# A change to a kernel

A Trainium2 kernel in raw Bass. Each change is traced through the code before it is run; then its result is given, and at the end why.

## The kernel

This version passes the check below. Parts that the changes do not touch are left out, as marked.

~~~python
from contextlib import ExitStack
import concourse.bass as bass
from concourse import mybir
ALU = mybir.AluOpType
ACT = mybir.ActivationFunctionType
AX = mybir.AxisListType
F32 = mybir.dt.float32
BF16 = mybir.dt.bfloat16
F16 = mybir.dt.float16
F32R = mybir.dt.float32r
I32 = mybir.dt.int32
P = 128
# ... lines 13 to 15 left out
W = 5
PT = 125
C = 5
SLOTS = C * W
# ... lines 20 to 28 left out
UNIT = 8
GROUP = 4
UNITS = P // UNIT
# ... lines 32 to 38 left out
SUM_GROUPS = ((0, 1), (2, 3), (4,))
# ... lines 40 to 42 left out
SLOT = 256
# ... lines 44 to 65 left out
def tiles_holding(blocks):
    given, per_block, worst = STAGE_AT[-2], 2 * PT * W, 0
    for far in range(EXPERTS + 1):
        behind = max(0, C - 1 - blocks)
        more = min(per_block * behind, PT * W * behind * far)
        for rows in range(0, min(per_block, PT * W * far) * blocks + 1):
            ahead = min(given, (rows + more) // SLOT) if behind else rows // SLOT
            worst = max(worst, ahead + (per_block * blocks - rows + (EXPERTS - far) * (SLOT - 1)) // SLOT)
# ... lines 74 to 93 left out
def gps_layer(nc, x, src, dst, gnn_w1, gnn_b1, gnn_w2, gnn_b2, w_qkv, mem_kv, w_out, b_out, g_out,
              g_pre, router_w, moe_w1, moe_b1, moe_w2, moe_b2, out):
    ctx = ExitStack()
    with ctx:
# ... lines 98 to 232 left out
            counts = sb("counts", [P, BUFFERS, P, KEYS], F16, st)
# ... lines 234 to 264 left out
            before = sb("before", [P, P], BF16, st)
# ... lines 266 to 376 left out
        counts_ok = sem("counts_ok")
# ... lines 378 to 474 left out
        def _(sp):
# ... lines 476 to 519 left out
            for k in range(SPILLED):
                sp.wait_ge(counts_ok, UNITS * (k + 1))
                sp.dma_start(kept[k], counts[:, k % BUFFERS].rearrange("p s j -> p (s j)")).then_inc(kept_ok[k], 16)
                clear(len(ZERO_PIECES) - SPILLED + k)
            sp.wait_ge(built, 2 * UNITS * CH)
# ... lines 525 to 624 left out
        FIRST = 11
# ... lines 626 to 628 left out
        def _(v):
# ... lines 630 to 774 left out
            def hot_unit(slot, unit):
                pairs = UNIT // PAIR
                column = P * FIRST_ORDER[unit // UNITS] + UNIT * (unit % UNITS)
                val = places[:, column // PAIR:column // PAIR + pairs].rearrange("p g w s -> p (g w) s")
                v.tensor_tensor(hot[:, slot].rearrange("p g w n s -> p (g w) n s"), iota_j[:, :, :].unsqueeze(1).to_broadcast([P, 2 * pairs, P, PAIR]),
                                val.unsqueeze(2).to_broadcast([P, 2 * pairs, P, PAIR]), ALU.is_equal).then_inc(hot_ready, 1)
            qv = qkv[0:PT, :, 0:HID].rearrange("p n (h d) -> p n h d", h=HEADS)
            qr = qred[0:PT, :].rearrange("p (n h) -> p n h", h=HEADS)
            QUERY_PARTS = ((0, 13), (13, SLOTS))
            def query_part(part):
                sl = slice(*QUERY_PARTS[part])
                n = QUERY_PARTS[part][1] - QUERY_PARTS[part][0]
                return qv[:, sl], qr[:, sl], qr[:, sl].unsqueeze(3).to_broadcast([PT, n, HEADS, HEAD_DIM])
            def query_start(part):
                q, r, rb = query_part(part)
                st.did(v.tensor_reduce(r, q, AX.X, ALU.max))
                st.wait()
                v.tensor_tensor(q, q, rb, ALU.subtract).then_inc(q_sub, 1)
            def query_end(part):
                q, r, rb = query_part(part)
                v.wait_ge(q_exp, part + 1)
                st.did(v.tensor_reduce(r, q, AX.X, ALU.add))
                st.wait()
                st.did(v.reciprocal(r, r))
                st.wait()
                v.tensor_tensor(q, q, rb, ALU.mult).then_inc(q_done, 1)
            def block_done(c):
                v.wait_ge(projected_h_ok, W * c + W)
                h = hs[0:PT, W * c:W * c + W, :]
                st.wait()
                v.tensor_tensor(h, h, node_scale[0:PT, W * c:W * c + W].unsqueeze(2).to_broadcast([PT, W, HID]), ALU.mult).then_inc(hs_ok, 1)
            def start_acc(c):
                for n in range(W * c, W * c + W):
                    v.scalar_tensor_tensor(acc[0:PT, n, :], acc[0:PT, n, :], acc_scale[0:PT, 0, n:n + 1], b2_all[0:PT, :],
                                           ALU.mult, ALU.add).then_inc(acc_scaled, 1)
            def take_mix(g):
                n0, tiles = TILE_GROUPS[g]
                for t in range(0, tiles, 2):
                    pair, width = (n0 + t) // 2, min(2, tiles - t)
                    v.wait_ge(attended, pair + 1)
                    v.tensor_tensor(mix[0:PT, n0 + t:n0 + t + width, :], mix_bank(pair)[0:PT, 0:DIM * width].rearrange("p (t f) -> p t f", f=DIM),
                                    bout_all[0:PT, :].unsqueeze(1).to_broadcast([PT, width, DIM]), ALU.add).then_inc(attended_ok, 1)
            def add_mix(g):
                n0, tiles = TILE_GROUPS[g]
                now = slice(n0, n0 + tiles)
                v.wait_ge(attended_norm_ok, g + 1)
                st.did(v.tensor_scalar(small[0:PT, 3, now], small[0:PT, 3, now], 1e-12, 1.0 / DIM ** 0.5, ALU.max, ALU.mult))
                st.wait()
                st.did(v.reciprocal(mnorm[0:PT, now], small[0:PT, 3, now]))
                st.wait()
                for n in range(n0, n0 + tiles):
                    v.scalar_tensor_tensor(mix[0:PT, n, :], mix[0:PT, n, :], mnorm[0:PT, n:n + 1], gout_all[0:PT, :], ALU.mult, ALU.mult).then_inc(mix_scaled, 1)
                for n in range(n0, n0 + tiles):
                    v.wait_ge(mix_scaled, n + 1)
                    v.scalar_tensor_tensor(acc[0:PT, n, :], acc[0:PT, n, :], acc_scale[0:PT, 1, n:n + 1], mix[0:PT, n, :],
                                           ALU.add, ALU.add).then_inc(acc_mixed, 1)
            def hs_low(layer, c, n):
                v.wait_ge(hs_high_ok, n + 1)
                now = slice(W * c, W * c + W)
                v.scalar_tensor_tensor(hs2[0:PT, now, 1, :], hs[0:PT, now, :], scale[0:PT, 0, layer:layer + 1],
                                       hs2[0:PT, now, 0, :], ALU.mult, ALU.subtract).then_inc(hs_low_ok, 1)
            v.wait_ge(q_used, 4)
            for n in range(FIRST - 1, SLOTS):
                unit = n - FIRST + 1
                if unit:
                    node_low(n)
                if unit >= 2:
                    v.wait_ge(built, 2 * unit - 2)
                hot_unit(unit % 2, unit)
                if unit == 1:
                    v.wait_ge(degree_root_ok, 1)
                    v.reciprocal(dinv[0:PT, :], small[0:PT, 1, :]).then_inc(dinv_ok, 1)
                    scale_of_nodes(0)
                    node_var(1)
                if unit == 2:
                    node_rstd(1)
                    block_done(0)
                if unit == 3:
                    node_norm(1)
                    scale_of_nodes(1)
                    v.tensor_scalar(acc_scale[0:PT, 0, :], rstd[0:PT, :], 1.0, None, ALU.add).then_inc(acc_scale_ok, 1)
# ... lines 856 to 873 stand in the diff
                v.memset(memvT[:, P:P + 1], 1.0).then_inc(mem_ok, 1)
                v.memset(qkv[0:PT, :, QKV:QKV + 1], 1.0).then_inc(mem_ok, 1)
                v.tensor_reduce(kmax[0:PT, :], keys.rearrange("p n f -> p f n"), AX.X, ALU.max).then_inc(kmax_ok, 1)
            def key_spread():
                v.wait_ge(kmax_in, 1)
                st.did(v.tensor_reduce(kmax_col[:, 0:1], psC[:, 512:512 + PT], AX.X, ALU.max))
                v.tensor_copy(memvT[:, 0:P], psC[0:MEM, 896:896 + P]).then_inc(mem_ok, 1)
                st.did(v.tensor_copy(memkT[:], psC[0:MEM, 768:768 + P]))
                st.wait()
                st.did(v.tensor_tensor(kmax_col[:, 0:1], kmax_col[:, 0:1], kmax_col[:, 1:2], ALU.max))
                st.wait()
                v.tensor_scalar(kmax_mat[:], ident[:], 0.0, kmax_col[:, 0:1], ALU.mult, ALU.add).then_inc(kmax_mat_ok, 1)
            def key_start():
                keys = qkv[0:PT, :, HID:2 * HID]
                v.wait_ge(kmax_spread, 1)
                v.tensor_tensor(keys, keys, psC[0:PT, 640:640 + HID].unsqueeze(1).to_broadcast([PT, SLOTS, HID]), ALU.subtract).then_inc(k_sub, 1)
                v.tensor_tensor(memkT[:], memkT[:], psC[0:MEM, 640:640 + HID], ALU.subtract).then_inc(k_sub, 1)
                st.did(v.memset(ctx_m[:], 0.0))
            def context_heads():
                v.wait_ge(context_in, 1)
                st.did(v.tensor_copy(ctx_sb[:], psA[:, 0:P + 1]))
                st.wait()
                st.did(v.reciprocal(zinv[:], ctx_sb[:, P:P + 1]))
                st.wait()
                for h in range(HEADS):
                    s = slice(h * HEAD_DIM, (h + 1) * HEAD_DIM)
                    v.tensor_scalar(ctx_m[s, s], ctx_sb[s, s], zinv[s, :], HEAD_DIM ** -0.5, ALU.mult, ALU.mult).then_inc(context_ok, 1)
            def context_take():
                v.wait_ge(context_turned, 1)
                v.tensor_copy(ctxT[:], psA[:, 512:512 + P]).then_inc(context_turned_ok, 1)
            def wmix_take():
                v.wait_ge(wmix_in, 1)
                v.tensor_copy(wmix[:], psD[:, 0:DIM]).then_inc(wmix_ok, 1)
                v.wait_ge(in_late, 32)
            next_hot(UNITS + 2)
            next_hot(UNITS + 3)
            v.nop().then_inc(merge_used, 1)
            v.nop().then_inc(hs_ok, 1)
            v.wait_ge(projected_h_ok, SLOTS)
            st.wait()
            def sums_add(nth, g):
                v.wait_ge(sums_out, SG * nth + g + 1)
                to = sum_place(nth, g).rearrange("p (d f) -> p d f", f=HID)
                v.tensor_tensor(to, sum_parts(g)[:, :, 0, :], to, ALU.add).then_inc(sums_added, 1)
            def sums_low(chunk, nth, g):
                v.wait_ge(sums_high_ok, SG * nth + g + 1)
                v.scalar_tensor_tensor(sum_part(1, chunk, g), sum_place(nth, g), 1.0 / P, sum_part(0, chunk, g),
                                       ALU.mult, ALU.subtract).then_inc(sums_low_ok, 1)
            def new_hs(n):
                c = BLOCK_ORDER[n]
                post_v = post[0:PT, :].rearrange("p (d f) -> p d f", d=W)
                block = slice(W * c, W * c + W)
                dv = dinv[0:PT, block].unsqueeze(2).to_broadcast([PT, W, HID])
                v.wait_ge(hs_ok, n + (C + 1))
                v.wait_ge(merged, n + 1)
                v.scalar_tensor_tensor(post_v, (psD, psA)[n % 2][0:PT, 0:W * HID].rearrange("p (d f) -> p d f", d=W), scale[0:PT, 1, 0:1],
                                       hs[0:PT, block, :], ALU.mult, ALU.add).then_inc(merge_used, 1)
                v.wait_ge(merge_used, n + 2)
                st.did(v.tensor_tensor(post_v, post_v, dv, ALU.mult))
                st.wait()
                st.did(v.tensor_tensor(post_v, post_v, b1_all[0:PT, :].unsqueeze(1).to_broadcast([PT, W, HID]), ALU.add))
                st.wait()
                v.scalar_tensor_tensor(hs[0:PT, block, :], post_v, 0.0, dv, ALU.max, ALU.mult).then_inc(hs_ok, 1)
            due = {UNITS // 2 - 1: 0, UNITS - 3: 1}
            for i in range(CH - 1):
                k = FIRST_ORDER[i]
                for r in range(UNITS):
                    unit = UNITS * (i + 1) + 2 + r
                    if UNITS + 4 <= unit < UNITS * CH:
                        v.wait_ge(built, 2 * unit - 2)
                        hot_unit(unit % 2, unit)
                    if r in due:
                        g = due[r]
                        if g:
                            sums_low(k, i, g - 1)
                        elif i:
                            sums_low(FIRST_ORDER[i - 1], i - 1, SG - 1)
                        sums_add(i, g)
                sums_low(k, i, SG - 2)
                sums_add(i, SG - 1)
# ... lines 954 to 964 left out
            for n in range(2):
                hs_low(1, BLOCK_ORDER[n], C + n)
            key_spread()
            new_hs(4)
            for n in range(2, C):
                hs_low(1, BLOCK_ORDER[n], C + n)
# ... lines 971 to 1294 left out
        def _(pe):
# ... lines 1296 to 1367 left out
            def build(g, j, slot, ps):
                if j % 2 == 0:
                    pe.wait_ge(hot_ready, g // 2 + 1)
                    if g >= 4:
                        pe.wait_ge(counts_ok, g // 2 - 1)
# ... lines 1373 to 1379 left out
            for n in range(SLOTS):
# ... lines 1381 to 1387 left out
                if n >= FIRST:
                    for j in range(2):
                        g = 2 * (n - FIRST) + j
                        build(g, j, (n - FIRST) % 2, (psA, psD)[(n - FIRST) % 2])
            for unit in range(SLOTS - FIRST, UNITS):
                for j in range(2):
                    build(2 * unit + j, j, unit % 2, (psA, psD)[unit % 2])
            pe.wait_ge(projected_h_ok, SLOTS)
            pe.wait_ge(projected_qkv_ok, SLOTS)
            pe.wait_ge(node_low_ok, SLOTS)
            def key_tops():
                pe.wait_ge(kmax_ok, 1)
                pe.wait_ge(scale_ok, 1)
                pe.transpose(psC[:, 512:512 + PT], kmax[0:PT, :], ident[0:PT, 0:PT])
                pe.transpose(psC[0:MEM, 768:768 + P], mem_k[:], ident[:, :])
                pe.transpose(psC[0:MEM, 896:896 + P], mem_v[:], ident[:, :]).then_inc(kmax_in, 1)
            def key_top_spread():
                pe.wait_ge(kmax_mat_ok, 1)
                pe.matmul(psC[:, 640:640 + P], kmax_mat[:], ident[:, :], start=True, stop=True).then_inc(kmax_spread, 1)
            def context():
                pe.wait_ge(merge_used, C)
                pe.wait_ge(mem_ok, 3)
                pe.wait_ge(k_exp, 1)
                for n in range(SLOTS):
                    pe.matmul(psA[:, 0:P + 1], qkv[0:PT, n, HID:2 * HID], qkv[0:PT, n, 2 * HID:3 * HID + 1], start=(n == 0), stop=False)
                pe.wait_ge(mem_exp, 1)
                pe.matmul(psA[:, 0:P + 1], memkT[:], memvT[:], start=False, stop=True).then_inc(context_in, 1)
            def context_turn():
                pe.wait_ge(context_ok, HEADS)
                pe.transpose(psA[:, 512:512 + P], ctx_m[:], ident[:, :]).then_inc(context_turned, 1)
            def mix_weights():
                pe.wait_ge(context_turned_ok, 1)
                pe.wait_ge(in_late, 32)
                pe.wait_ge(merge_used, C + 1)
                pe.matmul(psD[:, 0:DIM], ctxT[:], wout[:], start=True, stop=True).then_inc(wmix_in, 1)
            def q_transposes(g):
                if g == 0:
                    pe.wait_ge(q_done, 2)
                    pe.wait_ge(k_exp, 1)
                    pe.wait_ge(k_sub, 2)
                if g >= 2:
                    pe.wait_ge(q_transposed_ok, g - 1)
                n0, tiles = TILE_GROUPS[g]
                for t in range(tiles):
                    m = pe.transpose((psC, psD)[g % 2][:, 512 + PT * t:512 + PT * t + PT], qkv[0:PT, n0 + t, 0:HID], ident[0:PT, 0:PT])
                m.then_inc(q_transposed, 1)
            def attend(g):
                n0, tiles = TILE_GROUPS[g]
                if g == 0:
                    pe.wait_ge(wmix_ok, 1)
                pe.wait_ge(q_transposed_ok, g + 1)
                for t in range(tiles):
                    pair = (n0 + t) // 2
                    if t % 2 == 0 and pair >= 3:
                        pe.wait_ge(attended_ok, pair - 2)
                    m = pe.matmul(mix_bank(pair)[0:PT, DIM * (t % 2):DIM * (t % 2) + DIM], qT[:, g % 2, PT * t:PT * t + PT], wmix[:], start=True, stop=True)
                    if t % 2 == 1 or t == tiles - 1:
                        m.then_inc(attended, 1)
            SUM_LIST = [(g, a, d) for g, ds in enumerate(SUM_GROUPS) for a in range(SLOTS) for d in ds]
            BY_BLOCK = [(g, W * c + m, d) for c in BLOCK_ORDER for g, ds in enumerate(SUM_GROUPS) for m in range(W) for d in ds]
            def add_sum(buf, order, i, nth):
                g, a, d = order[i]
                first, last = all(o[0] != g for o in order[:i]), all(o[0] != g for o in order[i + 1:])
                if first and nth:
                    pe.wait_ge(sums_added, SG * (nth - 1) + g + 1)
                if nth == 0 and i < 2 * SLOTS and i % (2 * W) == 0:
                    pe.wait_ge(hs_low_ok, a // W + 1)
                if nth == CH and i % SLOTS == 0:
                    pe.wait_ge(hs_low_ok, C + i // SLOTS + 1)
                m = pe.matmul(sum_bank(g, d), counts5[0:PT, buf, a, d, :], hs2[0:PT, a, :, :].rearrange("p q f -> p (q f)"),
                              start=first, stop=last, skip_group_check=True)
                if last:
                    m.then_inc(summed, 1)
            def merge(n):
                c, ps = BLOCK_ORDER[n], (psD, psA)[n % 2]
                pe.wait_ge(merge_used, max(n, 1))
                pe.wait_ge(sums_low_ok, SG * (FIRST_ORDER.index(chunks_of(c)[0]) + 1))
                for lo, hi in ((0, 512), (512, W * HID)):
                    for k in chunks_of(c):
                        for part in range(2):
                            m = pe.matmul(ps[0:PT, lo:hi], sel[:, k, PT * c:PT * c + PT], part2[:, part, k, lo:hi],
                                          start=(k == chunks_of(c)[0] and part == 0), stop=(k == chunks_of(c)[-1] and part == 1))
# ... lines 1470 to 1485 stand in the diff
                    add_sum(k % BUFFERS, SUM_LIST, i, k)
            pe.wait_ge(counts_ok, UNITS * CH)
            merge(0)
            merge(1)
            for i in range(2 * SLOTS):
                add_sum((CH - 1) % BUFFERS, SUM_LIST, i, CH - 1)
            merge(2)
            merge(3)
            for i in range(2 * SLOTS, len(SUM_LIST)):
                add_sum((CH - 1) % BUFFERS, SUM_LIST, i, CH - 1)
            key_tops()
            merge(4)
            key_top_spread()
            def second_sums(i, lo, hi):
                if i >= BUFFERS and lo == 0:
                    pe.wait_ge(kept_ok[FIRST_ORDER.index(SECOND_ORDER[i])], 32)
                for n in range(lo, hi):
                    add_sum(i % BUFFERS, SUM_LIST if i else BY_BLOCK, n, CH + i)
            def merge_transposed(c):
                pe.wait_ge(sums_low_ok, SG * (CH + SECOND_ORDER.index(chunks_of(c)[-1]) + 1))
                if c:
                    pe.wait_ge(second_sums_ok, 2 * c)
                for d in range(W):
                    o = psD[:, PT * d:PT * d + PT] if d < 4 else psD[:, 512:512 + PT]
                    if d == 4 and c:
                        pe.wait_ge(second_ok, W * (c - 1) + 1)
                    for part in range(2):
                        pe.matmul(o, hs2[0:PT, W * c + d, part, :], diag[0:PT, 0:PT], start=part == 0, stop=False)
                    for k in chunks_of(c):
                        for part in range(2):
                            m = pe.matmul(o, part2[:, part, k, HID * d:HID * d + HID], sel[:, k, PT * c:PT * c + PT],
                                          start=False, stop=(k == chunks_of(c)[-1] and part == 1))
                m.then_inc(merged, 1)
            def times_w2(c):
                pe.wait_ge(second_sums_ok, 2 * c + 2)
                if c:
                    pe.wait_ge(second_ok, W * c)
                    pe.wait_ge(token_full_ok, 3 * c)
                for d in NODE_ORDER:
                    m = pe.matmul(w2_out(c, d), aggT[:, d, 0:PT], w2g[:], start=True, stop=True)
                m.then_inc(second_in, 1)
            def token_transposes(c, js):
                if js[0] == 0:
                    pe.wait_ge(tok_ok, W * (c + 1))
                    if c:
                        pe.wait_ge(token_full_ok, 3 * c)
                        pe.wait_ge(members_ok, c)
                    if c == C - 2:
                        pe.wait_ge(total_used, 1)
                for j in js:
                    if c == C - 1:
                        o = psD[:, P * (j % 8):P * (j % 8) + PT]
                    else:
                        o = psA[:, P * j:P * j + PT] if j < 8 else psC[:, 512 + P * (j - 8):512 + P * (j - 8) + PT]
                    m = pe.transpose(o, rows[0:PT, c, j % W, P * (j // W):P * (j // W) + P], ident[0:PT, 0:PT])
                m.then_inc(tok_transposed, 1)
            def logits(c):
                pe.wait_ge(token_full_ok, 3 * c + 3)
                if c:
                    pe.wait_ge(members_ok, c)
                for d in range(W):
                    for k in range(2):
                        m = pe.matmul(logits_of(c)[:, EXPERTS * d:EXPERTS * d + EXPERTS], tokT[:, k, PT * d:PT * d + PT], wr[:, k, :], start=(k == 0), stop=(k == 1))
                m.then_inc(logit_in, 1)
            def ranks(c):
                pe.wait_ge(member_ok, c + 1)
                pe.matmul(ranks_of(c), before[0:PT, 0:PT], member[0:PT, :, :].rearrange("p n e -> p (n e)"), start=True, stop=False, skip_group_check=True)
                if c:
                    pe.wait_ge(members_ok, c)
                    pe.matmul(ranks_of(c).rearrange("p (n e) -> p n e", e=EXPERTS), all_ones[0:PT, 0:PT], passed[0:PT, c].unsqueeze(1).to_broadcast([PT, W, EXPERTS]),
                              start=False, stop=False, skip_group_check=True)
                for d in range(W - 1):
                    m = pe.matmul(ranks_of(c)[:, EXPERTS * (d + 1):].rearrange("p (n e) -> p n e", e=EXPERTS), all_ones[0:PT, 0:PT],
                                  member[0:PT, d:d + 1, :].to_broadcast([PT, W - 1 - d, EXPERTS]), start=False, stop=d == W - 2, skip_group_check=True)
                m.then_inc(rank_in, 1)
            def totals(s):
                pe.wait_ge(members_ok, STAGE_BLOCKS[s])
                if s:
                    pe.wait_ge(total_used, s)
                counted = passed[0:PT, 1:C + 1].rearrange("p c e -> p (c e)") if s == STAGES - 1 else passed[0:PT, STAGE_BLOCKS[s]]
# ... lines 1566 to 1687 left out
                            for k in range(2):
                                m = pe.matmul(o, (h_hi, h_lo)[a][:, t % 2, k, P * q:P * q + P],
                                              (w2_hi, w2_lo)[b][:, bass.ds(e, 1), k, :].rearrange("p a f -> p (a f)"), start=(i == 0 and k == 0), stop=(i == 2 and k == 1))
                        m.then_inc(down, 1)
                if t == 0:
                    token_transposes(4, range(8))
        @block.scalar
        def _(act):
            sa = Steps(act, scalar_done)
            act.wait_ge(range_ok, 1)
            for c in range(TCH):
                if c == TCH - 1:
                    act.wait_ge(in_wcat, IN_WCAT)
                    act.wait_ge(mean_of_ok, 1)
                    for k in range(2):
                        act.activation(mean_of[:, 1 + k, :], mean_of[:, 0, :], ACT.Copy, scale=gpre[:, k:k + 1]).then_inc(mean_of_ok, 1)
                act.activation(dist[:, c, :], iota_s[:], ACT.Abs, bias=t_sum[:, c:c + 1], scale=2.0).then_inc(dist_ok, 1)
            def node_high(n):
                act.wait_ge(node_transposed, n + 1)
                if n >= 2:
                    act.wait_ge(projected, n - 1)
                act.copy(nodeT_hi[:, n % 2], psB[:, 512 * (n % 2):512 * (n % 2) + 256].rearrange("p (k q) -> p k q", k=2)[:, :, 0:PT]).then_inc(node_high_ok, 1)
            def node_std(part):
                now = slice(*NORM_PARTS[part])
                act.wait_ge(var_ok, part + 1)
                act.activation(small[0:PT, 3, now], small[0:PT, 2, now], ACT.Sqrt).then_inc(std_ok, 1)
            def node_root(part):
                now = slice(*NORM_PARTS[part])
                act.wait_ge(xn_square_ok, part + 1)
                act.activation(xnorm[0:PT, now], xnorm[0:PT, now], ACT.Sqrt).then_inc(std_ok, 1)
            act.wait_ge(wcat_ok, 3)
            act.copy(wcat_hi[:], wcat[:]).then_inc(wcat_high_ok, 1)
            act.activation(w_abs[:], wcat[:, :, 0:HID], ACT.Abs).then_inc(w_abs_ok, 1)
            QUERY_PARTS = ((0, 13), (13, SLOTS))
            def q_exponential(part):
                sl = slice(*QUERY_PARTS[part])
                act.wait_ge(q_sub, part + 1)
                act.activation(qkv[0:PT, sl, 0:HID], qkv[0:PT, sl, 0:HID], ACT.Exp).then_inc(q_exp, 1)
            def k_exponential():
                act.wait_ge(k_sub, 1)
                act.activation(qkv[0:PT, :, HID:2 * HID], qkv[0:PT, :, HID:2 * HID], ACT.Exp).then_inc(k_exp, 1)
                act.wait_ge(k_sub, 2)
                act.activation(memkT[:], memkT[:], ACT.Exp).then_inc(mem_exp, 1)
            def take_counts(unit):
                k, u = unit // UNITS, unit % UNITS
                if u == 0 and k >= BUFFERS:
                    act.wait_ge(summed, SG * (k - BUFFERS + 1))
                    act.wait_ge(kept_ok[k - BUFFERS], 16)
                act.wait_ge(built, 2 * unit + 2)
                act.copy(counts[:, k % BUFFERS, UNIT * u:UNIT * u + UNIT, :].rearrange("p (h s) j -> p h (s j)", h=2),
                         (psA, psD)[unit % 2][:, :].rearrange("p (h x) -> p h x", h=2)[:, :, 0:GROUP * KEYS]).then_inc(counts_ok, 1)
            def hs_high(layer, c):
                now = slice(W * c, W * c + W)
                act.activation(hs2[0:PT, now, 0, :], hs[0:PT, now, :], ACT.Copy,
                               scale=scale[0:PT, 0, layer:layer + 1]).then_inc(hs_high_ok, 1)
            def first_high(c):
                act.wait_ge(hs_ok, c + 1)
                if c == 0:
                    act.wait_ge(scale_ok, 1)
                hs_high(0, c)
            node_high(0)
            node_high(1)
            node_std(0)
            node_root(0)
            for n in range(SLOTS):
                if 2 <= n + 1 < SLOTS:
                    node_high(n + 1)
                act.wait_ge(projected, n + 1)
                act.copy(hs[0:PT, n, :], psC[0:PT, 512 * (n % 2):512 * (n % 2) + HID]).then_inc(projected_h_ok, 1)
                for part, (n0, n1) in enumerate(NORM_PARTS):
                    if n == n0:
                        act.wait_ge(xnorm_ok, part + 1)
                act.activation(qkv[0:PT, n, 0:QKV], psC[0:PT, 512 * (n % 2) + HID:512 * (n % 2) + 512], ACT.Copy,
                               scale=xnorm[0:PT, n:n + 1]).then_inc(projected_qkv_ok, 1)
                if n == FIRST - 1:
                    act.wait_ge(degree_ok, 1)
                    act.activation(small[0:PT, 1, :], small[0:PT, 0, :], ACT.Sqrt).then_inc(degree_root_ok, 1)
                if n >= FIRST:
                    take_counts(n - FIRST)
                if n == FIRST:
# ... lines 1768 to 1779 stand in the diff
            def q_copy(g):
                tiles = TILE_GROUPS[g][1]
                act.wait_ge(q_transposed, g + 1)
                if g >= 2:
                    act.wait_ge(attended, (TILE_GROUPS[g - 1][0] + 1) // 2)
                act.copy(qT[:, g % 2, 0:PT * tiles], (psC, psD)[g % 2][:, 512:512 + PT * tiles]).then_inc(q_transposed_ok, 1)
            def squares(g):
                n0, tiles = TILE_GROUPS[g]
                for n in range(n0, n0 + tiles):
                    act.wait_ge(attended_ok, n // 2 + 1)
                    sa.did(act.activation(square[0:PT, n - n0, :], mix[0:PT, n, :], ACT.Square, accum_out=small[0:PT, 2, n:n + 1]))
                sa.wait()
                act.activation(small[0:PT, 3, n0:n0 + tiles], small[0:PT, 2, n0:n0 + tiles], ACT.Sqrt).then_inc(attended_norm_ok, 1)
            def sums_high(chunk, nth, g):
                if SG * nth + g >= 2:
                    act.wait_ge(sums_low_ok, SG * nth + g - 1)
                act.wait_ge(summed, SG * nth + g + 1)
                act.copy(sum_place(nth, g).rearrange("p (d f) -> p d f", f=HID), sum_parts(g)[:, :, 1, :]).then_inc(sums_out, 1)
                act.wait_ge(sums_added, SG * nth + g + 1)
                act.activation(sum_part(0, chunk, g), sum_place(nth, g), ACT.Copy, scale=1.0 / P).then_inc(sums_high_ok, 1)
            due = {UNITS // 2 - 1: 0, UNITS - 3: 1}
            for i, k in enumerate(FIRST_ORDER):
                for r in range(UNITS if i < CH - 1 else 0):
                    if i or r >= 2:
                        take_counts(UNITS * (i + 1) + r)
                    if r in due:
                        sums_high(k, i, due[r])
                for g in range(SG - 1 if i < CH - 1 else 0, SG):
                    sums_high(k, i, g)
            for n, c in enumerate(BLOCK_ORDER):
                act.wait_ge(hs_ok, C + n + 2)
                hs_high(1, c)
            act.wait_ge(merged, C)
            def second_high(i, g):
                sums_high(SECOND_ORDER[i], CH + i, g)
            def agg_copy(c):
                act.wait_ge(merged, C + c + 1)
                act.wait_ge(second_in, c + 1)
                if c == 0:
                    act.wait_ge(acc_mixed, SLOTS)
                act.copy(aggT[:, 0:4, 0:PT], psD[:, 0:4 * PT].rearrange("p (d q) -> p d q", d=4)).then_inc(second_sums_ok, 1)
                act.copy(aggT[:, 4, 0:PT], psD[:, 512:512 + PT]).then_inc(second_sums_ok, 1)
            def std(c):
                act.wait_ge(var_ok, c + 3)
                act.activation(small[0:PT, 3, 0:W], small[0:PT, 2, 0:W], ACT.Sqrt).then_inc(std_ok, 1)
            def token_copies(c, parts=TOKEN_PARTS):
                if c:
                    act.wait_ge(logit_in, c)
                for k, d0, d1, ps in parts:
                    if (k, d0) == (0, 0):
                        act.wait_ge(tok_transposed, c + 1)
                    act.copy(tokT[:, k, PT * d0:PT * d1].rearrange("p (d q) -> p d q", q=PT),
                             ps.rearrange("p (d q) -> p d q", q=P)[:, :, 0:PT]).then_inc(token_full_ok, 1)
            def tokens(c):
                a = acc[0:PT, W * c:W * c + W, :]
                act.wait_ge(token_scale_ok, c + 1)
                for d in range(W):
                    act.activation(rows[0:PT, c, d, 0:DIM], a[:, d, :], ACT.Identity, bias=shift[0:PT, d:d + 1],
                                   scale=rstd[0:PT, d:d + 1]).then_inc(tok_ok, 1)
            def gap_tanh(c):
                act.wait_ge(logit_ok, c + 1)
                act.activation(half_gap[0:PT], gap[0:PT], ACT.Tanh, scale=-0.5).then_inc(prob_tanh, 1)
            act.preload_act_table(ACT.Exp)
            q_exponential(0)
            k_exponential()
            q_exponential(1)
            act.preload_act_table(ACT.Sqrt)
            for g in range(SG):
                second_high(0, g)
            second_high(1, 0)
            second_high(1, 1)
            q_copy(0)
            second_high(1, 2)
            q_copy(1)
            squares(0)
            q_copy(2)
            squares(1)
            second_high(2, 0)
            q_copy(3)
            squares(2)
# ... lines 1860 to 1982 left out
~~~

## The check

Each version is built for the chip and then run in the instruction-level simulator with its race detector on. The run must end, and the outputs must be finite and agree with the reference within bounds. A version can fail by a data race, a semaphore race, a deadlock, NaN or inf, wrong values, a read of memory that it has not written, or a refusal by the build. The simulator fills memory that was never written with NaN and refuses most reads of bytes that still belong to an earlier tile. The race detector takes semaphore waits and drains, with what follows from them, as order. Queue order serves between TensorE's matmuls and transposes, except in the row-tile case below; on another engine it does not order a compute instruction's write after an earlier compute instruction's read, whatever the distance. It also counts as data races, when nothing orders them, two engines on one PSUM bank and 32-partition quadrant, reads included; two matmuls from different row tiles of one tiling mode into one bank and quadrant; and two Pool instructions in which different Q7 cores both read or both write the same 16 partitions, the cores being counted from each operand's start partition. A wait on an engine's compute instruction covers its earlier compute instructions. Most reads of SBUF or PSUM bytes last written under another tensor's name are refused, padding included.

## Change 1, to the kernel above

~~~diff
--- before.py
+++ after.py
@@ -856,18 +856,17 @@
                     v.scalar_tensor_tensor(acc_scale[0:PT, 1, :], mv[0:PT, :, 0], -1.0, rstd[0:PT, :], ALU.mult, ALU.mult).then_inc(acc_scale_ok, 1)
                 if unit in (5, 7, 11):
                     block_done((5, 7, 11).index(unit) + 1)
-                if unit in (4, 8):
+                if unit in (4, 8, 12):
                     hs_low(0, unit // 4 - 1, unit // 4 - 1)
             def next_hot(unit):
                 v.wait_ge(built, 2 * unit - 2)
                 hot_unit(unit % 2, unit)
             next_hot(SLOTS - FIRST + 1)
+            next_hot(UNITS)
             block_done(C - 1)
-            hs_low(0, 2, 2)
-            next_hot(UNITS)
             hs_low(0, 3, 3)
+            next_hot(UNITS + 1)
             hs_low(0, 4, 4)
-            next_hot(UNITS + 1)
             def key_top():
                 keys = qkv[0:PT, :, HID:2 * HID]
                 st.did(v.tensor_reduce(kmax_col[:, 1:2], mem_k[:], AX.X, ALU.max))
@@ -1470,16 +1469,21 @@
                 m.then_inc(merged, 1)
             pe.wait_ge(consts, 9)
             pe.nop().then_inc(second_in, 1)
-            FIRST_ALONE = 2
+            FIRST_ALONE, FIRST_AHEAD = 2, 6 * W
             for k in range(CH - 1):
                 due = 0
                 for j in range(2 * UNITS):
                     g = 2 * UNITS * (k + 1) + j
+                    alone, ahead = (FIRST_ALONE, FIRST_AHEAD) if k == 0 else (0, 0)
+                    if k == 0 and j == alone:
+                        pe.wait_ge(counts_ok, UNITS)
+                        while due < ahead:
+                            add_sum(0, SUM_LIST, due, 0)
+                            due += 1
                     build(g, j, j // 2 % 2, (psA, psD)[j // 2 % 2])
-                    alone = FIRST_ALONE if k == 0 else 0
-                    if j == alone:
+                    if k and j == 0:
                         pe.wait_ge(counts_ok, UNITS * (k + 1))
-                    while (2 * UNITS - alone) * due < (len(SUM_LIST) - 6) * (j + 1 - alone):
+                    while (2 * UNITS - alone) * (due - ahead) < (len(SUM_LIST) - 6 - ahead) * (j + 1 - alone):
                         add_sum(k % BUFFERS, SUM_LIST, due, k)
                         due += 1
                 for i in range(due, len(SUM_LIST)):
@@ -1768,12 +1772,11 @@
                     node_std(1)
                 if n == FIRST + 1:
                     node_root(1)
-                if n in (FIRST + 2, FIRST + 6):
+                if n in (FIRST + 2, FIRST + 6, FIRST + 10):
                     first_high((n - FIRST) // 4)
             take_counts(SLOTS - FIRST)
-            first_high(2)
+            first_high(3)
             take_counts(SLOTS - FIRST + 1)
-            first_high(3)
             first_high(4)
             take_counts(UNITS)
             take_counts(UNITS + 1)
~~~

### Trace

1. The diff, hunk by hunk.
 - Vector loop: `hs_low` also runs at unit 12, as `hs_low(0, 2, 2)`. The tail becomes hot 15, hot 16, `block_done(4)`, `hs_low(0,3,3)`, hot 17, `hs_low(0,4,4)`. It touches `hs2`, `hot`, `hot_ready`, `hs_low_ok`.
 - PE first sums: `FIRST_AHEAD = 6 * W` = 30. For k == 0, j == 2 there is a wait on `counts_ok` and up to 30 adds before `build`. The old wait at j == `alone` is kept only for k > 0. The pacing condition now subtracts `ahead`. It touches `counts`, `hs2`, the sum banks, `counts_ok`.
 - Scalar: `first_high(2)` moves to n = 21 and `first_high(3)` to after `take_counts(14)`. It touches `hs2` and `hs_high_ok`.

2. Does the earlier `first_high(2)` have its input? At n = 21 ScalarE runs `take_counts(10)`, then `act.wait_ge(hs_ok, c + 1)` with c = 2, so 3. VectorE issues `block_done(0)` at unit 2, block 1 at unit 5 and block 2 at unit 7. Block 2 needs `projected_h_ok` 15, given by ScalarE at n = 14. No cycle here. The high halves remain in order 0, 1, 2, 3, 4, so `hs_high_ok` = n+1 still names the right block.

3. Does VectorE at unit 12 (n = 22) stall for ever on `hs_high_ok` 3? ScalarE reaches `first_high(2)` after `take_counts(10)`, which waits `built` 22. PE builds unit 10 with `hot_ready` 11 and `counts_ok` 9, all from earlier units. VectorE has already issued hot 12 at that point. The wait is met.

4. The tail. Hot 16 waits `built` 30, that is unit 14 built. PE needs `hot_ready` 15 and `counts_ok` 13 for that, both available. `block_done(4)` waits `projected_h_ok` 25, given at n = 24 ahead of `take_counts(13)`. `first_high(3)` waits `hs_ok` 4, from `block_done(3)` at unit 11. `hs_low(0,3,3)` waits `hs_high_ok` 4, after `take_counts(14)` (`built` 30). Hot 17 waits `built` 32, and PE builds unit 15 in the loop before its sums. `first_high(4)` waits `hs_ok` 5, which VectorE gives before `hs_low(0,3,3)`. The tail has no cycle.

5. The intended PE order. `SUM_LIST` has 50 + 50 + 25 = 125 entries. Group 0 has i = 2a + d. The waits in `add_sum` at i = 0, 10, 20 ask for `hs_low_ok` 1, 2, 3, which VectorE gives by unit 12. i = 30 and 40 ask for 4 and 5. So 30 adds cover a = 0..14 and need only the first three blocks; the amount fits. Build of unit 17 no longer precedes the `counts_ok` 16 wait, but it asks for 16 itself.

6. The pacing loop by hand for k = 0, j = 0. `due = 0`, `alone, ahead = 2, 30`. The new `if k == 0 and j == alone` is false. `build(32, 0, ...)` runs. `if k and j == 0` is false because k is 0. Then the condition `(2 * UNITS - alone) * (due - ahead) < (len(SUM_LIST) - 6 - ahead) * (j + 1 - alone)` reads 30 * (0 - 30) = -900 against 89 * (-1) = -89. Is it false, as it was before? Before, it was 30 * 0 < 119 * (-1), false. Now -900 < -89 is true, so adds start at once. They continue while 30 * (due - 30) < -89: due = 27 gives -90, true; due = 28 gives -60, false. 28 adds are issued at j = 0. At j = 1 the right side is 0, and due 28 and 29 give -60 and -30, so two more run. At j = 2 `due` is already 30; the guarded `while due < ahead` is empty and the wait on 16 comes after all 30 adds.

7. What do these adds read? `counts5[0:PT, buf, a, d, :]` with buf 0. The definition of `counts5` is left out, but `counts` is `[P, BUFFERS, P, KEYS]`, a and d select the key, and the last dim is the remaining one of 128 slots. The product is later used with all partitions as `part2[:, part, k, ...]` against `sel[:, k, ...]`. So each add reads slots 0..127, including 120..127. Those are written by `take_counts(15)`: `counts[:, 0, UNIT * u:UNIT * u + UNIT, :]` with u = 15, giving `counts_ok` 16.

8. Does another wait order that copy before the adds? PE passed `build(32)`, which asks `hot_ready` 17 and `counts_ok` >= 32 // 2 - 1 = 15, covering units 0..14. `hot_ready` 17 comes from hot 16 on VectorE, which waited `built` 30 and nothing on unit 15's copy. `hs_low_ok` 1, 2, 3 come from VectorE units 4, 8 and 12, earlier still. `projected_h_ok` and `projected_qkv_ok` at 25 belong to n = 24 on ScalarE, ahead of `take_counts(14)`. `build(33, 1)` waits on nothing, as its `j % 2` is 1. `consts` 9 has its increments in lines left out; the old code needed its explicit `counts_ok` 16 in front of the sums, and none of the printed waits replaces it. The ScalarE write of slots 120..127 is thus unordered with the PE reads.

9. Timing. Between `counts_ok` 15 and `take_counts(15)`, ScalarE now runs `first_high(3)` over 5 * HID elements, and then the copy itself covers 2 * GROUP * KEYS elements. The Trainium skill gives about 0.83 ns per element plus a fixed part for an ACTIVATE, so the copy ends microseconds later while PE can already be adding. The reads can even meet bytes no one has written in buffer 0. That is the same missing order seen from the other side.

10. Remaining places. For k >= 1, `alone, ahead` are 0, 0, and the condition equals the old one; `counts_ok` 16(k+1) is waited after the build at j = 0, before any add. In the j >= 2 trips of k = 0, j = 2 gives 30 * (due - 30) < 89, so i = 30, 31, 32 are added and wait `hs_low_ok` 4; i = 40 falls at j = 5 and waits 5, given by `hs_low(0,4,4)` before hot 18. Those are sound. The start and stop flags follow the list index and are unchanged.

11. Weighing. Semaphore order in the tail holds and no deadlock appears. The certain fault is the pacing loop going negative at j = 0, which sends 30 adds ahead of the `counts_ok` 16 wait. They read slots 120..127 of `counts` while `take_counts(15)` may still have to write them. The forecast is a data race on `counts` between ScalarE's copy and PE's matmuls; a report of unwritten or NaN bytes is the second possibility, depending on which is met first.

Verdict before the run: it fails with a data race (chance of passing: 4 in 100).

### Result

The version read memory that it had not written, or went out of bounds.

~~~text
RuntimeError: Attempt to read data for sbuf tensor counts (id: 104) accessed memory that's potentially conflicting with
  - r_hot (line 99, 
~~~

## Trying a fix

Steps 6 to 8 found it: pacing at `j == 0` issues 28 adds before `counts_ok` 16. The message, cut after "line 99,", names `counts` (id 104) and likely its earlier occupant `r_hot`. Pacing must begin at `j >= alone`; moving the wait earlier would abandon `FIRST_ALONE`.

~~~diff
--- before.py
+++ after.py
@@ -1484,5 +1484,5 @@
                     if k and j == 0:
                         pe.wait_ge(counts_ok, UNITS * (k + 1))
-                    while (2 * UNITS - alone) * (due - ahead) < (len(SUM_LIST) - 6 - ahead) * (j + 1 - alone):
+                    while j >= alone and (2 * UNITS - alone) * (due - ahead) < (len(SUM_LIST) - 6 - ahead) * (j + 1 - alone):
                         add_sum(k % BUFFERS, SUM_LIST, due, k)
                         due += 1
~~~

No add now runs at j = 0 or 1. At j = 2 the wait on `counts_ok` 16 precedes all 30 adds, and unit 15 is already built, so `take_counts(15)` can finish. Adds 30 to 32 follow `build(34)` and need `hs_low_ok` 4, issued before hot 17. Later k keep their old schedule. The remaining risk is a fault in left-out lines that the first stop hid, for instance a bank or buffer shared with the earlier adds; the printed waits show none. Chance of passing: 90 in 100.

The patched version passed the check.

The pass bears out the missing order as the fault. The patch cures it: the 30 adds follow the `counts_ok` 16 wait, and `FIRST_AHEAD` stays. It gives up only the unintended adds at j = 0 and 1. The other hunks passed only together with it; the patched version was not run on a chip.

## Why change 1 failed

The rule comes from the check: most reads of SBUF or PSUM bytes last written under another tensor's name are refused, and this read of `counts` was one. Before the change the left side of the pacing condition was never negative (0 < -119 and 0 < 0 are false), so the wait came first. By the code nothing else printed orders copy and read, so a chip could sum leftover bytes silently (not run).

The trace in hindsight. Steps 6 to 8 reached the cause. Step 11 went wrong in the ranking: it put "a data race on `counts`" first and unwritten bytes second.

Step 9 had the deciding fact, "bytes no one has written in buffer 0", but called it the same order seen from another side. It did not ask which report comes first. This is the first filling: `take_counts` waits for the reuse of a buffer only from `k >= BUFFERS`, and the copies before unit 15 write only slots 0 to 119. A premature read thus probably finds no `counts` data in the last eight slots, and the check refuses such a read.

Step 9's "microseconds later" was not derived, since `HID` and `KEYS` are not printed. Step 8's "waits on nothing" for `build(33, 1)` held only for the printed part of `build`.

To carry over. When a pacing inequality gains an offset, evaluate it at the first trips, where `due - ahead` is negative, and check that no work slips ahead of a guarded wait. If the early read meets a buffer's first filling, weigh a refused read above a race report.
